# A whole graph-attention layer in raw Bass: pre-norm projection, score tables, split fp16 features and a bitmask fp8 attention pass, with hand-placed semaphores

A Trainium2 kernel in raw Bass, reviewed for correctness before it was run.

## The reference

~~~python
import numpy as np
import jax
import jax.numpy as jnp
def _softmax(x, axis=-1):
    return jax.nn.softmax(x, axis=axis)
def _gelu(x):
    return jax.nn.gelu(x, approximate=True)
def _silu(x):
    return jax.nn.silu(x)
def _sigmoid(x):
    return jax.nn.sigmoid(x)
def _layernorm(x, axis=-1, eps=1e-5):
    m = jnp.mean(x, axis=axis, keepdims=True)
    v = jnp.var(x, axis=axis, keepdims=True)
    return (x - m) / jnp.sqrt(v + eps)
def _scatter_add(tgt, idx, src, axis=0):
    return tgt.at[idx].add(src)
def _segment_sum(src, seg, n):
    return jax.ops.segment_sum(src, seg, n)
kernel_name = 'mk_adj_preln_d1_adj_512_c4a3c4'
def setup_inputs(seed: int = 0):
    np.random.seed(seed)
    _w = jnp.asarray
    def _rec_inputs():
        import jax
        import jax.numpy as jnp
        _gk = jax.random.key(seed)
        x = -0.0005963 + 1.001 * jax.random.normal(jax.random.fold_in(_gk, 1), (6144, 512), jnp.float32)
        _a = jax.random.bernoulli(jax.random.fold_in(_gk, 2), 0.00520833, (6144, 6144))
        _a = jnp.logical_or(_a, jnp.swapaxes(_a, -1, -2))
        _a = jnp.logical_or(_a, jnp.eye(6144, dtype=bool))
        adj = _a.astype(jnp.int32)
        return x, adj
    x, adj = _rec_inputs()
    def _L0_gnn_setup():
        import jax, jax.numpy as jnp
        import numpy as np
        N = 6144
        IN_FEATS = 512
        OUT_FEATS = 64
        NHEADS = 8
        ALPHA = 0.2
        NEG_BIG = -9000000000000000.0
        key = jax.random.key(seed)
        k_x, k_adj, k_w, k_a1, k_a2 = jax.random.split(key, 5)
        x = jax.random.normal(k_x, (N, IN_FEATS), dtype=jnp.float32)
        adj = jax.random.randint(k_adj, (N, N), 0, 2, dtype=jnp.int32)
        gain = 1.414
        bw = gain * np.sqrt(6.0 / (IN_FEATS + OUT_FEATS))
        W = jax.random.uniform(k_w, (NHEADS, IN_FEATS, OUT_FEATS), jnp.float32, -bw, bw)
        ba = gain * np.sqrt(6.0 / (OUT_FEATS + 1))
        a1 = jax.random.uniform(k_a1, (NHEADS, OUT_FEATS), jnp.float32, -ba, ba)
        a2 = jax.random.uniform(k_a2, (NHEADS, OUT_FEATS), jnp.float32, -ba, ba)
        return {'x': x, 'adj': adj, 'W': W, 'a1': a1, 'a2': a2}
    _L0_gnn_all = _L0_gnn_setup()
    _L0_gnn_in = {k: v for k, v in _L0_gnn_all.items() if k in ('W', 'a1', 'a2', )}
    del _L0_gnn_all
    return {
        "x": x,
        "adj": adj,
        "L0_gnn_W": _L0_gnn_in["W"],
        "L0_gnn_a1": _L0_gnn_in["a1"],
        "L0_gnn_a2": _L0_gnn_in["a2"],
    }
def reference(x, adj, L0_gnn_W, L0_gnn_a1, L0_gnn_a2):
    import jax
    import jax.numpy as jnp
    def _L0_gnn_ref(x, adj, W, a1, a2):
        import jax, jax.numpy as jnp
        import numpy as np
        N = 6144
        IN_FEATS = 512
        OUT_FEATS = 64
        NHEADS = 8
        ALPHA = 0.2
        NEG_BIG = -9000000000000000.0
        h = jnp.einsum('ni,hif->hnf', x, W)
        s1 = jnp.einsum('hnf,hf->hn', h, a1)
        s2 = jnp.einsum('hnf,hf->hn', h, a2)
        scores = jax.nn.leaky_relu(s1[:, :, None] + s2[:, None, :], negative_slope=ALPHA)
        scores = jnp.where(adj[None] > 0, scores, NEG_BIG)
        att = jax.nn.softmax(scores, axis=-1)
        out = jnp.einsum('hnm,hmf->hnf', att, h)
        out = jnp.transpose(out, (1, 0, 2)).reshape(N, NHEADS * OUT_FEATS)
        return jax.nn.elu(out)
    h = jnp.maximum(_layernorm(x, axis=-1), 0.0)
    x = x + _L0_gnn_ref(h, adj, L0_gnn_W, L0_gnn_a1, L0_gnn_a2)
    return x
_drawn_inputs = setup_inputs
def setup_inputs(seed=0):
    import zlib
    import numpy as np
    out = dict(_drawn_inputs(seed))
    spreads = {}
    factors = {}
    for name, (base, spread) in spreads.items():
        noise = np.random.default_rng([zlib.crc32(name.encode()), seed]).standard_normal(out[name].shape)
        drawn = base * np.exp(spread * noise) if base else spread * noise
        out[name] = jnp.asarray(drawn.astype(out[name].dtype))
    for name, factor in factors.items():
        out[name] = (out[name] * factor).astype(out[name].dtype)
    return out
~~~

## The kernel

A first version; none has passed the check yet.

The kernel normalises `x`, projects it with all eight heads' weights and keeps `s1`, `s2` and `h` on the chip. Meanwhile the integer adjacency is packed to bytes and transposed by DMA. Because leaky-relu splits each softmax weight into products of per-row and per-column factors, the N×N weights are built only as fp8 powers of two, by ANDing a sign compare, a pattern and the adjacency bytes. TensorE multiplies these by fp16 high and low parts of the scaled features, and GpSimd normalises, applies elu and adds the residual. Phases 1, 3 and 4 are double-buffered or ringed, with counting semaphores that start at the number of free slots.

~~~python
import concourse.bass as bass
from concourse import mybir
from contextlib import ExitStack
def gat_kernel(nc, x, adj, w, a1, a2, out):
    dt = mybir.dt
    f32, f16, bf16, f8, i32, i16, u8, i8 = (dt.float32, dt.float16, dt.bfloat16, dt.float8e5, dt.int32,
                                           dt.int16, dt.uint8, dt.int8)
    ALU = mybir.AluOpType
    ACT = mybir.ActivationFunctionType
    AX = mybir.AxisListType
    N, D = x.shape
    H, _, F = w.shape
    P = 128
    KC = D // P
    HF = H * F
    FE = F + 1
    NU = N // (2 * P)
    NT = 2 * NU
    BT = 8
    NB = NT // BT
    BN = BT * P
    NS = NB * H
    UG = 8
    G = NU // UG
    RING = 4
    PART = 2 * 2 * 2 * FE
    CH = 4
    AC = CH * 2 * P
    NAC = N // AC
    TOP = 0x78
    SLOPE = 0.2
    EPS = 1e-5
    SCRATCH = 32 * 1024
    PI = 6
    s1t_dram = nc.dram_tensor("s1t_dram", (H, N), f32).ap()
    parts_dram = nc.dram_tensor("parts_dram", (H, NU, P, PART), f16).ap()
    x_tiles = x.rearrange("(u j e) d -> u j e d", j=P, e=2)
    adj_tiles = adj.rearrange("(u j e) m -> u e j m", j=P, e=2)
    xb_tiles = x.rearrange("(b u j e) d -> b j u e d", u=BT // 2, j=P, e=2)
    out_tiles = out.rearrange("(b u j e) d -> b j u e d", u=BT // 2, j=P, e=2)
    with ExitStack() as ctx:
        def sb(name, shape, dtype):
            return ctx.enter_context(nc.sbuf_tensor(name, shape, dtype))
        def sem(name):
            return ctx.enter_context(nc.semaphore(name))
        def carve(region, at, shape, dtype, size):
            n = size
            for s in shape:
                n *= s
            piece = region[:, at:at + n].bitcast(dtype)
            if len(shape) > 1:
                names = "abcdef"[:len(shape)]
                piece = piece.rearrange(f"p ({' '.join(names)}) -> p {' '.join(names)}",
                                        **dict(zip(names, shape)))
            return piece, at + n
        AT_BYTES = 2 * NU * BN * 2
        arena = sb("arena", [P, AT_BYTES // 2 + NT * H * FE * 4], u8)
        adj_t, ring_at = carve(arena, 0, (2 * NU, BN), i16, 2)
        adj_t32, _ = carve(arena, 0, (2 * NU, BN // 2), i32, 4)
        hx, _ = carve(arena, AT_BYTES // 2, (NT, H, FE), f32, 4)
        parts, ring_at = carve(arena, ring_at, (2, CH, 2, 2, 2 * FE), f16, 2)
        s1b, ring_at = carve(arena, ring_at, (2, BN), f32, 4)
        cmp8, _ = carve(arena, ring_at, (RING, BN, 2), u8, 1)
        cmps, _ = carve(arena, ring_at, (RING, BN, 2), i8, 1)
        cmp32, ring_at = carve(arena, ring_at, (RING, BN // 2), i32, 4)
        b8, _ = carve(arena, ring_at, (RING, BN, 2), f8, 1)
        b32, ring_at = carve(arena, ring_at, (RING, BN // 2), i32, 4)
        c8, _ = carve(arena, ring_at, (RING, BN, 2), f8, 1)
        c32, ring_at = carve(arena, ring_at, (RING, BN // 2), i32, 4)
        sums, ring_at = carve(arena, ring_at, (BT, 2, FE), f32, 4)
        assert ring_at <= AT_BYTES // 2 + NT * H * FE * 4
        adj_in = sb("adj_in", [P, 2, AC], i32)
        mask = sb("mask", [P, N], u8)
        mask_units = mask[:, :].bitcast(bf16)
        neg_s2 = sb("neg_s2", [P, NT, H], f32)
        pattern = sb("pattern", [P, NU * H * 4], u8)
        pattern8 = pattern[:, :].bitcast(f8).rearrange("p (u h r e) -> p r e u h", h=H, r=2, e=2)
        pattern32 = pattern[:, :].bitcast(i32)
        coef = sb("coef", [P, H, NT, 2], f32)
        h_sum = sb("h_sum", [P, H, FE], f32)
        em = sb("em", [P, NT, H], f32)
        fm = sb("fm", [P, NT, H], f32)
        zero_col = sb("zero_col", [P, 1], f32)
        scratch = sb("scratch", [P, SCRATCH], u8)
        at = 0
        s_all, at = carve(scratch, at, (NT, 2 * H), f32, 4)
        h_colsum, at = carve(scratch, at, (HF,), f32, 4)
        keep = at
        xin, at = carve(scratch, at, (2, 2, D), f32, 4)
        w_sq, _ = carve(scratch, at, (KC, HF), f32, 4)
        hn_t, at = carve(scratch, at, (2, KC, 2, P), f32, 4)
        w_sb, at = carve(scratch, at, (KC, HF), f32, 4)
        v_sb, at = carve(scratch, at, (KC, 2 * H), f32, 4)
        assert at <= SCRATCH
        a_b, _ = carve(scratch, keep, (2, HF), f32, 4)
        wa, _ = carve(scratch, keep + 4096, (2, HF), f32, 4)
        at = keep
        temps = []
        for _ in range(5):
            tmp, at = carve(scratch, at, (NT, H), f32, 4)
            temps.append(tmp)
        scaled, at3 = carve(scratch, 0, (2, 2, H, FE), f32, 4)
        staged, at3 = carve(scratch, at3, (2, H, 2, 2, 2 * FE), f16, 2)
        assert at3 <= SCRATCH
        res, at4 = carve(scratch, 0, (BT, D), f32, 4)
        wsum, at4 = carve(scratch, at4, (BT, FE), f32, 4)
        fill, at4 = carve(scratch, at4, (BT, FE), f32, 4)
        att, at4 = carve(scratch, at4, (BT, F), f32, 4)
        attneg, at4 = carve(scratch, at4, (BT, F), f32, 4)
        attexp, at4 = carve(scratch, at4, (BT, F), f32, 4)
        empty, at4 = carve(scratch, at4, (BT,), f32, 4)
        inverse, at4 = carve(scratch, at4, (BT,), f32, 4)
        assert at4 <= SCRATCH
        ident = sb("ident", [P, P], f32)
        ones = ident
        small = sb("small", [P, 96], f32)
        stats = small[:, 0:12].rearrange("p (e s) -> p e s", e=2)
        mv = small[:, 12:16].rearrange("p (e s) -> p e s", e=2)
        sd, rstd, nmr = small[:, 16:18], small[:, 18:20], small[:, 20:22]
        m2p, m2, h_bound, cscale = (small[:, 24 + 8 * i:32 + 8 * i] for i in range(4))
        s1t_sb = sb("s1t_sb", [H, 2, 2 * P], f32)
        bank = [ctx.enter_context(nc.psum_tensor(f"bank{i}", [P, 512], f32)) for i in range(8)]
        HALF = 2 * FE
        passed = {kind: sem(f"passed_{kind}") for kind in ("sp", "act", "pe", "dve", "pool")}
        def own(engine, kind):
            engine.sem_inc(passed[kind], 1)
        def within(value, count):
            return nc.s_assert_within(value, 0, count - 1, skip_runtime_bounds_check_because=(
                "a shift of a loop's index, whose range is fixed, rounds down"))
        def halved(tile, count):
            return within(tile >> 1, count)
        def block_of(step):
            return within(step >> (H.bit_length() - 1), NB)
        def mask_chunk(slot, chunk):
            return nc.vector.tensor_scalar(mask[:, bass.ts(chunk, AC)], adj_in[:, slot, :], 0.0, float(TOP),
                                           ALU.is_gt, ALU.mult)
        def transpose_mask(sp, pairs, columns):
            return sp.dma_start_transpose(adj_t[:, pairs, columns].bitcast(bf16), mask_units)
        with ExitStack() as c1:
            def sem1(name):
                return c1.enter_context(nc.semaphore(name))
            setup = sem1("setup")
            consts = sem1("consts")
            loaded = sem1("loaded")
            wa_ready = sem1("wa_ready")
            wa_summed = sem1("wa_summed")
            x_ready = [sem1(f"x_ready{k}") for k in range(2)]
            stat_steps = sem1("stat_steps")
            sd_ready = sem1("sd_ready")
            norm_ready = sem1("norm_ready")
            hn_ready = sem1("hn_ready")
            hnt_psum = sem1("hnt_psum")
            hnt_dve = sem1("hnt_dve")
            hnt_act = sem1("hnt_act")
            h_psum = sem1("h_psum")
            h_copied = sem1("h_copied")
            s_psum = sem1("s_psum")
            s_copied = sem1("s_copied")
            st_psum = sem1("st_psum")
            st_copied = sem1("st_copied")
            st_stored = sem1("st_stored")
            colsum_done = sem1("colsum_done")
            adj1_ready = [sem1(f"adj1_ready{k}") for k in range(2)]
            mask1_ready = sem1("mask1_ready")
            tile1_moved = sem1("tile1_moved")
            block = c1.enter_context(nc.Block())
            def unit_chunks(i, k):
                return [(2 * i + k // 3, c, NAC * (2 * i + k // 3) + c) for c in (2 * (k % 3), 2 * (k % 3) + 1)]
            @block.sync
            def _(sp):
                for c in range(KC):
                    sp.dma_start(w_sb[:, c, :].rearrange("p (h f) -> p h f", f=F),
                                 w[:, c * P:(c + 1) * P, :].rearrange("h p f -> p h f")).then_inc(loaded, 16)
                sp.dma_start(a_b[:, 0, :], a1.rearrange("h f -> (h f)").partition_broadcast(P)).then_inc(loaded, 16)
                sp.dma_start(a_b[:, 1, :], a2.rearrange("h f -> (h f)").partition_broadcast(P)).then_inc(loaded, 16)
                sp.wait_ge(wa_summed, 2 * KC)
                with sp.Fori(0, NU // PI) as i:
                    for k in range(PI):
                        n = PI * i + k
                        sp.wait_ge(hnt_psum, 2 * n + 2)
                        sp.dma_start(xin[:, k % 2], x_tiles[bass.ds(n, 1)].rearrange("u j e d -> (u j) e d")).then_inc(
                            x_ready[k % 2], 16)
                        if k == 3:
                            sp.wait_ge(mask1_ready, 2 + NAC * (2 * i + 1))
                            own(nc.sync, "sp")
                            transpose_mask(nc.sync, slice(0, NU), bass.ds(2 * i * P, P)).then_inc(tile1_moved, 16)
                        for _, c, q in unit_chunks(i, k):
                            sp.wait_ge(mask1_ready, q + 1)
                            sp.dma_start(adj_in[:, c % 2], adj_tiles[bass.ds(i, 1), k // 3, :, c * AC:(c + 1) * AC]
                                         .rearrange("u j m -> (u j) m")).then_inc(adj1_ready[c % 2], 16)
                    sp.wait_ge(mask1_ready, 2 + NAC * (2 * i + 2))
                    own(nc.sync, "sp")
                    transpose_mask(nc.sync, slice(0, NU), bass.ds((2 * i + 1) * P, P)).then_inc(tile1_moved, 16)
                for c in range(NAC):
                    sp.wait_ge(mask1_ready, NAC * BT + c + 1)
                    sp.dma_start(adj_in[:, c % 2], adj_tiles[BT // 2, BT % 2, :, c * AC:(c + 1) * AC]).then_inc(
                        adj1_ready[c % 2], 16)
            @block.gpsimd
            def _(pool):
                nc.gpsimd.memset(ident[:], 0.0).then_inc(setup, 1)
                pool.wait_ge(setup, 1)
                nc.gpsimd.affine_select(out=ident[:], in_=ident[:], compare_op=ALU.not_equal, fill=1.0, base=0,
                                        pattern=[[-1, P]], channel_multiplier=1).then_inc(consts, 1)
                nc.gpsimd.memset(hx[:, :, :, F:FE], 1.0).then_inc(consts, 1)
                nc.gpsimd.memset(h_colsum, 0.0).then_inc(colsum_done, 1)
                colsum = h_colsum.rearrange("p (h f) -> p h f", f=F)
                with pool.Fori(0, NU // PI) as i:
                    for k in range(PI):
                        n = PI * i + k
                        for e in range(2):
                            pool.wait_ge(h_copied, 2 + 2 * n + e + 1)
                            pool.wait_ge(colsum_done, 2 * n + e + 1)
                            nc.gpsimd.tensor_tensor(colsum, colsum, hx[:, bass.ds(2 * n + e, 1), :, 0:F].rearrange(
                                "p t h f -> p (t h) f"), ALU.add).then_inc(colsum_done, 1)
            @block.vector
            def _(dve):
                nc.vector.sem_inc(mask1_ready, 2)
                nc.vector.sem_inc(hnt_dve, 1)
                nc.vector.sem_inc(s_copied, 1)
                nc.vector.sem_inc(tile1_moved, 16)
                nc.vector.memset(zero_col[:], 0.0).then_inc(consts, 1)
                dve.wait_ge(loaded, 16 * (KC + 2))
                for c in range(KC):
                    for a in range(2):
                        m = 2 * c + a
                        if m >= 2:
                            dve.wait_ge(wa_summed, m - 1)
                        nc.vector.tensor_tensor(wa[:, a, :], w_sb[:, c, :], a_b[:, a, :], ALU.mult).then_inc(
                            wa_ready, 1)
                        dve.wait_ge(wa_ready, m + 1)
                        nc.vector.tensor_reduce(v_sb[:, c, a * H:(a + 1) * H], wa[:, a, :].rearrange(
                            "p (h f) -> p h f", f=F), AX.X, ALU.add).then_inc(wa_summed, 1)
                def statistics(i, k):
                    n = PI * i + k
                    dve.wait_ge(x_ready[k % 2], 16 * (PI // 2 * i + k // 2 + 1))
                    for e in range(2):
                        nc.vector.bn_stats(stats[:, e, :], xin[:, k % 2, e, :]).then_inc(stat_steps, 1)
                    for e in range(2):
                        dve.wait_ge(stat_steps, 5 * n + 1 + e)
                        own(nc.vector, "dve")
                        nc.vector.bn_aggr(mv[:, e, :], stats[:, e, :]).then_inc(stat_steps, 1)
                    dve.wait_ge(stat_steps, 5 * n + 4)
                    nc.vector.tensor_scalar(sd, mv[:, :, 1], EPS, None, ALU.add).then_inc(stat_steps, 1)
                    dve.wait_ge(sd_ready, n + 1)
                    nc.vector.reciprocal(rstd, sd).then_inc(norm_ready, 1)
                    dve.wait_ge(norm_ready, 2 * n + 1)
                    nc.vector.scalar_tensor_tensor(out=nmr, in0=mv[:, :, 0], scalar=-1.0, in1=rstd,
                                                   op0=ALU.mult, op1=ALU.mult).then_inc(norm_ready, 1)
                with dve.Fori(0, NU // PI) as i:
                    statistics(i, 0)
                    for k in range(PI):
                        n = PI * i + k
                        dve.wait_ge(hnt_psum, 4 + 2 * n + 1)
                        dve.wait_ge(st_psum, n + 1)
                        nc.vector.tensor_copy(hn_t[:, k % 2, :, 0, :], bank[0][:, :].rearrange(
                            "p (c j) -> p c j", c=KC)).then_inc(hnt_dve, 1)
                        if k + 1 < PI:
                            statistics(i, k + 1)
                        for tile, c, q in unit_chunks(i, k):
                            dve.wait_ge(adj1_ready[c % 2], 16 * (NAC // 2 * tile + c // 2 + 1))
                            dve.wait_ge(tile1_moved, 16 * (tile + 1))
                            mask_chunk(c % 2, c).then_inc(mask1_ready, 1)
                        dve.wait_ge(s_psum, n + 1)
                        nc.vector.tensor_copy(s_all[:, bass.ds(2 * n, 2), :], bank[4][:, 0:4 * H].rearrange(
                            "p (e a) -> p e a", e=2)).then_inc(s_copied, 1)
                for c in range(NAC):
                    dve.wait_ge(adj1_ready[c % 2], 16 * (NAC // 2 * BT + c // 2 + 1))
                    dve.wait_ge(tile1_moved, 16 * (BT + 1))
                    mask_chunk(c % 2, c).then_inc(mask1_ready, 1)
            @block.scalar
            def _(act):
                nc.scalar.sem_inc(hnt_act, 1)
                nc.scalar.sem_inc(h_copied, 2)
                nc.scalar.sem_inc(st_copied, 1)
                nc.scalar.sem_inc(st_stored, 32)
                act.wait_ge(consts, 3)
                def normalise(i, k):
                    n = PI * i + k
                    act.wait_ge(stat_steps, 5 * n + 5)
                    nc.scalar.activation(sd, sd, ACT.Sqrt, bias=zero_col[:, 0:1]).then_inc(sd_ready, 1)
                    act.wait_ge(norm_ready, 2 * n + 2)
                    for e in range(2):
                        nc.scalar.activation(xin[:, k % 2, e, :], xin[:, k % 2, e, :], ACT.Relu,
                                             bias=nmr[:, e:e + 1], scale=rstd[:, e:e + 1]).then_inc(hn_ready, 1)
                with act.Fori(0, NU // PI) as i:
                    normalise(i, 0)
                    for k in range(PI):
                        n = PI * i + k
                        act.wait_ge(hnt_psum, 4 + 2 * n + 2)
                        act.wait_ge(st_psum, n + 1)
                        nc.scalar.copy(hn_t[:, k % 2, :, 1, :], bank[1][:, :].rearrange(
                            "p (c j) -> p c j", c=KC)).then_inc(hnt_act, 1)
                        if k + 1 < PI:
                            normalise(i, k + 1)
                        for e in range(2):
                            act.wait_ge(h_psum, 2 * n + e + 1)
                            nc.scalar.copy(hx[:, bass.ds(2 * n + e, 1), :, 0:F].rearrange("p t h f -> p (t h) f"),
                                           bank[2 + e][:, :].rearrange("p (h f) -> p h f", f=F)).then_inc(h_copied, 1)
                        act.wait_ge(st_psum, 2 + n + 1)
                        act.wait_ge(st_stored, 16 * (n + 1))
                        nc.scalar.copy(s1t_sb[:, k % 2, :], bank[5][0:H, 0:2 * P]).then_inc(st_copied, 1)
                        act.wait_ge(st_copied, n + 2)
                        own(nc.scalar, "act")
                        act.dma_start(s1t_dram[:, bass.ds(n * (2 * P), 2 * P)], s1t_sb[:, k % 2, :]).then_inc(
                            st_stored, 16)
                act.wait_ge(st_stored, 16 * (NU + 2))
            @block.tensor
            def _(pe):
                nc.tensor.sem_inc(hnt_psum, 4)
                nc.tensor.sem_inc(st_psum, 2)
                pe.wait_ge(consts, 3)
                pe.wait_ge(wa_summed, 2 * KC)
                def transposes(i, k):
                    n = PI * i + k
                    for e in range(2):
                        pe.wait_ge(hn_ready, 2 * n + e + 1)
                        pe.wait_ge(hnt_act if e else hnt_dve, n + 1)
                        for c in range(KC):
                            last = nc.tensor.transpose(bank[e][:, c * P:(c + 1) * P],
                                                       xin[:, k % 2, e, c * P:(c + 1) * P], ident[:])
                        last.then_inc(hnt_psum, 1)
                def products(i, k):
                    n = PI * i + k
                    pe.wait_ge(hnt_dve, n + 2)
                    pe.wait_ge(hnt_act, n + 2)
                    pe.wait_ge(s_copied, n + 1)
                    for e in range(2):
                        for c in range(KC):
                            last = nc.tensor.matmul(bank[4][:, e * 2 * H:(e + 1) * 2 * H], hn_t[:, k % 2, c, e, :],
                                                    v_sb[:, c, :], start=(c == 0), stop=(c == KC - 1))
                    last.then_inc(s_psum, 1)
                    for e in range(2):
                        pe.wait_ge(h_copied, 2 * n + e + 1)
                        for c in range(KC):
                            last = nc.tensor.matmul(bank[2 + e][:, :], hn_t[:, k % 2, c, e, :], w_sb[:, c, :],
                                                    start=(c == 0), stop=(c == KC - 1))
                        last.then_inc(h_psum, 1)
                    pe.wait_ge(st_copied, n + 1)
                    for c in range(KC):
                        last = nc.tensor.matmul(bank[5][0:H, 0:2 * P], v_sb[:, c, 0:H], hn_t[:, k % 2, c, :, :],
                                                start=(c == 0), stop=(c == KC - 1))
                    last.then_inc(st_psum, 1)
                with pe.Fori(0, NU // PI) as i:
                    transposes(i, 0)
                    for k in range(PI):
                        if k + 1 < PI:
                            transposes(i, k + 1)
                        products(i, k)
        with ExitStack() as c2:
            def sem2(name):
                return c2.enter_context(nc.semaphore(name))
            partial = sem2("partial")
            reduced = sem2("reduced")
            shifted = sem2("shifted")
            exps = sem2("exps")
            lengths = sem2("lengths")
            bounded = sem2("bounded")
            sums_psum = sem2("sums_psum")
            steps2 = sem2("steps2")
            block = c2.enter_context(nc.Block())
            s1_all = s_all[:, :, 0:H]
            s2_all = s_all[:, :, H:2 * H]
            e_exp, f_exp, tgt, pow2, inv2 = temps
            def over_tiles(col):
                return col[:, None, :].broadcast_to([P, NT, H])
            @block.tensor
            def _(pe):
                pe.wait_ge(partial, 3)
                for c in range(KC):
                    last = nc.tensor.matmul(bank[1][:, :], ones[:, :], w_sq[:, c, :], start=(c == 0),
                                            stop=(c == KC - 1))
                last.then_inc(sums_psum, 1)
                nc.tensor.matmul(bank[0][:, :], ones[:, :], h_colsum, start=True, stop=True).then_inc(sums_psum, 1)
            @block.gpsimd
            def _(pool):
                pool.wait_ge(partial, 1)
                nc.gpsimd.partition_all_reduce(m2, m2p, P, bass.bass_isa.ReduceOp.max).then_inc(reduced, 1)
            @block.scalar
            def _(act):
                act.wait_ge(lengths, 1)
                nc.scalar.activation(h_bound, h_bound, ACT.Sqrt, bias=zero_col[:, 0:1], scale=float(D)).then_inc(
                    bounded, 1)
                act.wait_ge(shifted, 1)
                nc.scalar.activation(f_exp, e_exp, ACT.Exp, bias=zero_col[:, 0:1], scale=SLOPE).then_inc(exps, 1)
                act.wait_ge(exps, 1)
                nc.scalar.activation(e_exp, e_exp, ACT.Exp, bias=zero_col[:, 0:1]).then_inc(exps, 1)
                act.wait_ge(shifted, 2)
                nc.scalar.activation(coef[:, :, :, 0].rearrange("p h t -> p t h"), pow2, ACT.Exp,
                                     bias=zero_col[:, 0:1]).then_inc(exps, 1)
                act.wait_ge(shifted, 3)
                nc.scalar.activation(coef[:, :, :, 1].rearrange("p h t -> p t h"), inv2, ACT.Exp,
                                     bias=zero_col[:, 0:1]).then_inc(exps, 1)
            @block.vector
            def _(dve):
                done = 0
                def step(instruction):
                    nonlocal done
                    done += 1
                    instruction.then_inc(steps2, 1)
                    dve.wait_ge(steps2, done)
                nc.vector.tensor_reduce(m2p, s2_all.rearrange("p t h -> p h t"), AX.X, ALU.max).then_inc(partial, 1)
                nc.vector.tensor_tensor(w_sq, w_sb, w_sb, ALU.mult).then_inc(partial, 1)
                nc.vector.memset(ones[:, :], 1.0).then_inc(partial, 1)
                nc.vector.tensor_scalar(neg_s2[:, :, :], s2_all, -1.0, None, ALU.mult)
                dve.wait_ge(sums_psum, 1)
                nc.vector.tensor_reduce(h_bound, bank[1][:, :].rearrange("p (h f) -> p h f", f=F), AX.X,
                                        ALU.max).then_inc(lengths, 1)
                dve.wait_ge(reduced, 1)
                nc.vector.tensor_tensor(e_exp, s2_all, over_tiles(m2), ALU.subtract).then_inc(shifted, 1)
                step(nc.vector.tensor_tensor(tgt, s1_all, over_tiles(m2), ALU.add))
                nc.vector.tensor_scalar(pow2, tgt, 1.0 - SLOPE, 0.0, ALU.mult, ALU.min).then_inc(shifted, 1)
                nc.vector.tensor_scalar(inv2, tgt, SLOPE - 1.0, 0.0, ALU.mult, ALU.min).then_inc(shifted, 1)
                dve.wait_ge(bounded, 1)
                step(nc.vector.tensor_scalar(cscale, h_bound, 1.0, None, ALU.max))
                step(nc.vector.reciprocal(cscale, cscale))
                step(nc.vector.tensor_scalar(cscale, cscale, 8192.0, None, ALU.mult))
                dve.wait_ge(exps, 4)
                nc.vector.tensor_tensor(fm[:, :, :], f_exp, over_tiles(cscale), ALU.mult)
                step(nc.vector.tensor_scalar(e_exp, e_exp, 32768.0, None, ALU.mult))
                step(nc.vector.tensor_scalar(pow2.bitcast(i32), e_exp.bitcast(i32), 0x7F000000, None,
                                             ALU.bitwise_and))
                step(nc.vector.tensor_scalar(pow2, pow2, 2.0 ** -13, None, ALU.max))
                step(nc.vector.reciprocal(inv2, pow2))
                step(nc.vector.tensor_tensor(e_exp, e_exp, inv2, ALU.mult))
                nc.vector.tensor_tensor(em[:, :, :], e_exp, over_tiles(cscale), ALU.mult)
                for r in range(2):
                    for e in range(2):
                        nc.vector.tensor_copy(pattern8[:, r, e], pow2.rearrange("p (u e) h -> p e u h", e=2)[:, e],
                                              saturate=False)
                dve.wait_ge(sums_psum, 2)
                nc.vector.memset(h_sum[:, :, F:FE], float(N))
                nc.vector.tensor_copy(h_sum[:, :, 0:F], bank[0][:, :].rearrange("p (h f) -> p h f", f=F))
        with ExitStack() as c3:
            def sem3(name):
                return c3.enter_context(nc.semaphore(name))
            scaled_ready = [sem3("e_scaled"), sem3("f_scaled")]
            high_ready = [sem3("e_high"), sem3("f_high")]
            low_ready = [sem3("e_low"), sem3("f_low")]
            parts_stored = [sem3(f"parts_stored{k}") for k in range(2)]
            block = c3.enter_context(nc.Block())
            def factor(of, u):
                return of[:, bass.ds(2 * u, 2), :, None].broadcast_to([P, 2, H, FE])
            def part(slot, which, low):
                return staged[:, slot, :, :, which, low * FE:(low + 1) * FE].rearrange("p h e f -> p e h f")
            @block.gpsimd
            def _(pool):
                nc.gpsimd.sem_inc(scaled_ready[1], 1)
                with pool.Fori(0, NU) as u:
                    pool.wait_ge(low_ready[1], u + 1)
                    nc.gpsimd.tensor_tensor(scaled[:, 1], hx[:, bass.ds(2 * u, 2)], factor(fm, u), ALU.mult).then_inc(
                        scaled_ready[1], 1)
            @block.vector
            def _(dve):
                for which in range(2):
                    nc.vector.sem_inc(low_ready[which], 1)
                with dve.Fori(0, NU // 2) as i:
                    for k in range(2):
                        u = 2 * i + k
                        dve.wait_ge(low_ready[0], u + 1)
                        nc.vector.tensor_tensor(scaled[:, 0], hx[:, bass.ds(2 * u, 2)], factor(em, u),
                                                ALU.mult).then_inc(scaled_ready[0], 1)
                        for which in (1, 0):
                            dve.wait_ge(high_ready[which], u + 1)
                            nc.vector.tensor_tensor(part(k, which, 1), scaled[:, which], part(k, which, 0),
                                                    ALU.subtract).then_inc(low_ready[which], 1)
            @block.scalar
            def _(act):
                for k in range(2):
                    nc.scalar.sem_inc(parts_stored[k], 16)
                with act.Fori(0, NU // 2) as i:
                    for k in range(2):
                        u = 2 * i + k
                        act.wait_ge(parts_stored[k], 16 * (i + 1))
                        for which, before in ((1, 1), (0, 0)):
                            act.wait_ge(scaled_ready[which], u + 1 + before)
                            nc.scalar.copy(part(k, which, 0), scaled[:, which]).then_inc(high_ready[which], 1)
            @block.sync
            def _(sp):
                with sp.Fori(0, NU // 2) as i:
                    for k in range(2):
                        u = 2 * i + k
                        for which in range(2):
                            sp.wait_ge(low_ready[which], u + 2)
                        sp.dma_start(parts_dram[:, bass.ds(u, 1)].rearrange("h u p c -> p (h u) c"),
                                     staged[:, k].rearrange("p h e x c -> p h (e x c)")).then_inc(parts_stored[k], 16)
                for k in range(2):
                    sp.wait_ge(parts_stored[k], 16 * (NU // 2 + 1))
        s1_ready = sem("s1_ready")
        parts_ready = [sem(f"parts_ready{j}") for j in range(2)]
        adj_ready = [sem(f"adj_ready{j}") for j in range(2)]
        mask_ready = sem("mask_ready")
        tile_moved = sem("tile_moved")
        cmp_act = sem("cmp_act")
        cmp_dve = sem("cmp_dve")
        b_ready = sem("b_ready")
        c_ready = sem("c_ready")
        pair_done = sem("pair_done")
        sums_ready = sem("sums_ready")
        sums_taken = sem("sums_taken")
        wsum_ready = sem("wsum_ready")
        inverse_ready = sem("inverse_ready")
        att_ready = sem("att_ready")
        exp_ready = sem("exp_ready")
        pool_steps = sem("pool_steps")
        res_loaded = sem("res_loaded")
        res_stored = sem("res_stored")
        block = ctx.enter_context(nc.Block())
        PD0 = 2 * CH
        MASKED = NS - BT - 1
        MOVED = NS - BT
        DVE_CMP = (1, 4, 7)
        MASK_AT = (5, 7)
        ACT_N = 2 * UG - len(DVE_CMP)
        def act_count(k):
            return 2 * (k + 1) - sum(d <= k for d in DVE_CMP)
        def dve_count(k):
            return sum(d <= k for d in DVE_CMP)
        @block.sync
        def _(sp):
            sp.dma_start(s1b[:, 0, :], s1t_dram[0, 0:BN].partition_broadcast(P)).then_inc(s1_ready, 16)
            def step(s, with_adj, moves, with_s1):
                if with_s1:
                    sp.wait_ge(c_ready, RING + NU * s)
                    sp.wait_ge(s1_ready, 16 * (s + 1))
                    own(nc.sync, "sp")
                    nxt = s + 1
                    sp.dma_start(s1b[:, bass.ds(nxt & 1, 1), :].rearrange("p a n -> p (a n)"),
                                 s1t_dram[bass.ds(nxt & (H - 1), 1), bass.ds(block_of(nxt) * BN, BN)].rearrange(
                                     "a n -> (a n)").partition_broadcast(P)).then_inc(s1_ready, 16)
                def group(g):
                    for j in range(2):
                        sp.wait_ge(pair_done, UG * (G * s + g) + CH * j + CH)
                        own(nc.sync, "sp")
                        sp.dma_start(parts[:, j].rearrange("p u e x c -> p u (e x c)"),
                                     parts_dram[bass.ds(s & (H - 1), 1), bass.ds(UG * g + CH * j, CH)].rearrange(
                                         "h u p c -> p (h u) c")).then_inc(parts_ready[j], 16)
                        if with_adj:
                            sp.wait_ge(mask_ready, NAC + NAC * s + 2 * g + j - 1)
                            own(nc.sync, "sp")
                            tile = s + BT + 1
                            sp.dma_start(adj_in[:, j], adj_tiles[bass.ds(halved(tile, NT // 2), 1),
                                         bass.ds(tile & 1, 1), :, bass.ds((2 * g + j) * AC, AC)].rearrange(
                                             "u e j m -> (u e j) m")).then_inc(adj_ready[j], 16)
                group(0)
                if moves:
                    sp.wait_ge(mask_ready, NAC * (s + 1))
                    sp.wait_ge(c_ready, RING + NU * s)
                    own(nc.sync, "sp")
                    half = (block_of(s) + 1) & 1
                    transpose_mask(nc.sync, bass.ds(half * NU, NU), bass.ds((s & (BT - 1)) * P, P)).then_inc(
                        tile_moved, 16)
                with sp.Fori(1, G) as g:
                    group(g)
            with sp.Fori(0, MASKED) as s:
                step(s, True, True, True)
            step(MASKED, False, True, True)
            with sp.Fori(MOVED, NS - 1) as s:
                step(s, False, False, True)
            step(NS - 1, False, False, False)
        @block.scalar
        def _(act):
            def compare(s, g, k):
                act.wait_ge(c_ready, NU * s + UG * g + k + 1)
                for e in range(2):
                    if e == 0 or k not in DVE_CMP:
                        nc.scalar.activation(
                            cmps[:, k % RING, :, e], s1b[:, bass.ds(s & 1, 1), :].rearrange("p a n -> p (a n)"),
                            ACT.Sign, bias=neg_s2[:, bass.ds((UG * g + k) * 2 + e, 1), bass.ds(s & (H - 1), 1)]
                            .rearrange("p a b -> p (a b)"), scale=-1.0).then_inc(cmp_act, 1)
            def exponent(n):
                act.wait_ge(att_ready, n)
                nc.scalar.activation(attexp, attneg, ACT.Exp, bias=zero_col[:, 0:1]).then_inc(exp_ready, 1)
            def step(s):
                act.wait_ge(s1_ready, 16 * (s + 1))
                with act.Fori(0, G) as g:
                    for k in range(UG):
                        compare(s, g, k)
            step(0)
            with act.Fori(1, NS) as s:
                step(s)
                exponent(s)
            exponent(NS)
        @block.vector
        def _(dve):
            nc.vector.sem_inc(c_ready, RING)
            nc.vector.sem_inc(mask_ready, NAC)
            nc.vector.sem_inc(sums_ready, 8)
            nc.vector.sem_inc(tile_moved, 16)
            def pair(s, g, k):
                now = UG * (G * s + g) + k
                slot = k % RING
                if k in DVE_CMP:
                    nc.vector.tensor_scalar(cmp8[:, slot, :, 1], s1b[:, bass.ds(s & 1, 1), :].rearrange(
                        "p a n -> p (a n)"), neg_s2[:, bass.ds((UG * g + k) * 2 + 1, 1),
                                                    bass.ds(s & (H - 1), 1)].rearrange("p a b -> p (a b)"), 255.0,
                        ALU.is_gt, ALU.mult).then_inc(cmp_dve, 1)
                    dve.wait_ge(cmp_dve, len(DVE_CMP) * (G * s + g) + dve_count(k))
                dve.wait_ge(cmp_act, ACT_N * (G * s + g) + act_count(k))
                dve.wait_ge(pair_done, PD0 - RING + now + 1)
                half = block_of(s) & 1
                adjacency = adj_t32[:, bass.ds(half * NU + UG * g + k, 1), :].rearrange("p a n -> p (a n)")
                nc.vector.scalar_tensor_tensor(
                    out=b32[:, slot, :], in0=cmp32[:, slot, :],
                    scalar=pattern32[:, bass.ds((UG * g + k) * H + (s & (H - 1)), 1)], in1=adjacency,
                    op0=ALU.bitwise_and, op1=ALU.bitwise_and).then_inc(b_ready, 1)
                nc.vector.scalar_tensor_tensor(
                    out=c32[:, slot, :], in0=cmp32[:, slot, :], scalar=-1, in1=adjacency,
                    op0=ALU.bitwise_xor, op1=ALU.bitwise_and).then_inc(c_ready, 1)
            def take_sums(s):
                dve.wait_ge(pair_done, PD0 + NU * s)
                dve.wait_ge(sums_taken, s)
                for t in range(BT):
                    nc.vector.tensor_reduce(sums[:, t], bank[t][:, 0:2 * HALF].rearrange(
                        "p (x l f) -> p x f l", x=2, l=2), AX.X, ALU.add).then_inc(sums_ready, 1)
            def invert(n):
                dve.wait_ge(wsum_ready, n)
                nc.vector.reciprocal(inverse, wsum[:, :, F]).then_inc(inverse_ready, 1)
            def next_mask(s, g, j):
                dve.wait_ge(adj_ready[j], 16 * (G * s + g + 1))
                dve.wait_ge(tile_moved, 16 * (s + 2))
                mask_chunk(j, 2 * g + j).then_inc(mask_ready, 1)
            def step(s, masks, moved, before):
                dve.wait_ge(s1_ready, 16 * (s + 1))
                dve.wait_ge(tile_moved, 16 * (moved + 1))
                for k in range(UG):
                    pair(s, 0, k)
                    if k == 2 and before:
                        take_sums(s)
                    if masks and k in MASK_AT:
                        next_mask(s, 0, MASK_AT.index(k))
                if before:
                    invert(s)
                with dve.Fori(1, G) as g:
                    for k in range(UG):
                        pair(s, g, k)
                        if masks and k in MASK_AT:
                            next_mask(s, g, MASK_AT.index(k))
            step(0, True, 0, False)
            with dve.Fori(1, MASKED) as s:
                step(s, True, s, True)
            step(MASKED, False, MASKED, True)
            with dve.Fori(MOVED, NS) as s:
                step(s, False, MOVED, True)
            take_sums(NS)
            invert(NS)
        @block.tensor
        def _(pe):
            nc.tensor.sem_inc(pair_done, PD0)
            def step(s):
                def group(g, first, final):
                    for k in range(UG):
                        now = UG * (G * s + g) + k
                        if k % CH == 0:
                            pe.wait_ge(parts_ready[k // CH], 16 * (G * s + g + 1))
                        pe.wait_ge(b_ready, now + 1)
                        pe.wait_ge(c_ready, RING + now + 1)
                        own(nc.tensor, "pe")
                        for e in range(2):
                            for t in range(BT):
                                if first and k == 0 and e == 0:
                                    pe.wait_ge(sums_ready, 8 * s + t + 1)
                                    own(nc.tensor, "pe")
                                for which, of in enumerate((b8, c8)):
                                    last = nc.tensor.matmul(
                                        bank[t][:, which * HALF:(which + 1) * HALF],
                                        of[:, k % RING, t * P:(t + 1) * P, e], parts[:, k // CH, k % CH, e, which, :],
                                        start=(first and k == 0 and e == 0 and which == 0),
                                        stop=(final and k == UG - 1 and e == 1 and which == 1),
                                        skip_group_check=True)
                        last.then_inc(pair_done, 1)
                group(0, True, False)
                with pe.Fori(1, G) as g:
                    group(g, False, False)
            with pe.Fori(0, NS) as s:
                step(s)
        @block.gpsimd
        def _(pool):
            nc.gpsimd.sem_inc(sums_taken, 1)
            STEPS = 7
            sums_flat = sums.rearrange("p t x f -> p (t x) f")
            with pool.Fori(0, NB) as b:
                pool.dma_start(res.rearrange("p (u e) d -> p u (e d)", e=2),
                               xb_tiles[bass.ds(b, 1)].rearrange("b j u e d -> (b j) u (e d)")).then_inc(
                                   res_loaded, 16)
                with pool.Fori(0, H) as h:
                    s = H * b + h
                    base = STEPS * s
                    def after(n):
                        pool.wait_ge(pool_steps, base + n)
                    pool.wait_ge(sums_ready, 8 + 8 * (s + 1))
                    nc.gpsimd.tensor_tensor(sums_flat, sums_flat, coef[:, bass.ds(h, 1), bass.ds(BT * b, BT), :]
                                            .rearrange("p a t x -> p (a t x)")[:, :, None].broadcast_to(
                                                [P, 2 * BT, FE]), ALU.mult).then_inc(pool_steps, 1)
                    after(1)
                    nc.gpsimd.tensor_tensor(wsum, sums[:, :, 0, :], sums[:, :, 1, :], ALU.add).then_inc(
                        pool_steps, 1)
                    after(2)
                    own(nc.gpsimd, "pool")
                    nc.gpsimd.tensor_scalar(empty, wsum[:, :, F], 0.0, None, ALU.is_equal).then_inc(sums_taken, 1)
                    pool.wait_ge(sums_taken, s + 2)
                    nc.gpsimd.tensor_tensor(fill, h_sum[:, bass.ds(h, 1), :].broadcast_to([P, BT, FE]),
                                            empty[:, :, None].broadcast_to([P, BT, FE]), ALU.mult).then_inc(
                                                pool_steps, 1)
                    after(3)
                    nc.gpsimd.tensor_tensor(wsum, wsum, fill, ALU.add).then_inc(wsum_ready, 1)
                    pool.wait_ge(inverse_ready, s + 1)
                    nc.gpsimd.tensor_tensor(att, wsum[:, :, 0:F], inverse[:, :, None].broadcast_to([P, BT, F]),
                                            ALU.mult).then_inc(pool_steps, 1)
                    after(4)
                    own(nc.gpsimd, "pool")
                    nc.gpsimd.tensor_scalar(attneg, att, 0.0, None, ALU.min).then_inc(att_ready, 1)
                    nc.gpsimd.tensor_scalar(att, att, 0.0, -1.0, ALU.max, ALU.add).then_inc(pool_steps, 1)
                    after(5)
                    pool.wait_ge(exp_ready, s + 1)
                    nc.gpsimd.tensor_tensor(att, att, attexp, ALU.add).then_inc(pool_steps, 1)
                    after(6)
                    pool.wait_ge(res_loaded, 16 * (b + 1))
                    cols = res[:, :, bass.ds(h * F, F)]
                    nc.gpsimd.tensor_tensor(cols, cols, att, ALU.add).then_inc(pool_steps, 1)
                    after(7)
                pool.dma_start(out_tiles[bass.ds(b, 1)].rearrange("b j u e d -> (b j) u (e d)"),
                               res.rearrange("p (u e) d -> p u (e d)", e=2)).then_inc(res_stored, 16)
                pool.wait_ge(res_stored, 16 * (b + 1))
_INS = ["x", "adj", "L0_gnn_W", "L0_gnn_a1", "L0_gnn_a2"]
def kernel(**inputs):
    import numpy as _np
    import concourse.bacc as _bacc
    from concourse import mybir as _mybir
    from concourse.bass_utils import run_bass_kernel_spmd as _run
    nc = _bacc.Bacc("TRN2", target_bir_lowering=False, num_devices=1)
    arrays, args = {}, []
    for name in _INS:
        a = _np.ascontiguousarray(inputs[name])
        arrays[f"in_{name}"] = a
        args.append(nc.dram_tensor(f"in_{name}", a.shape, _mybir.dt.from_np(a.dtype), kind="ExternalInput").ap())
    shape = arrays["in_x"].shape
    args.append(nc.dram_tensor("out_0", shape, _mybir.dt.float32, kind="ExternalOutput").ap())
    gat_kernel(nc, *args)
    r = _run(nc, [arrays], core_ids=[0])
    return r.results[0]["out_0"]
~~~

## The check

The check is the build for the chip, then a run in the instruction-level simulator with its race detector on. The run must end, and the outputs must be finite and agree with the reference within bounds. The ways it can end:

A. it passes
B. a data race: two accesses to the same memory (SBUF, PSUM or DRAM) that nothing orders, a PSUM bank conflict among them
C. a semaphore race: a wait that different increments can meet, or an increment or clear that is not ordered with a wait and can change what the wait sees
D. deadlock or hang: instructions wait on each other for ever, whether the build finds the cycle, the simulator stops, or the run times out
E. NaN or inf turns up in an output or on the way
F. wrong values: finite, but they differ from the reference by more than the check allows
G. a read of memory that was never written or still holds another tile's data, or an access out of bounds
H. the build refuses the kernel: no space, an operand or instruction that the hardware rules do not allow, or a check of the builder such as low-precision accumulation
I. the chip stops the program with an error

## The review, before the run

**Space.** The arena is 148,992 bytes and all SBUF about 209,600 per partition, under the roughly 208 KiB usable. The carves fit: phase 1 scratch ends at 29,952, phase 3 at 24,960 and phase 4 at 26,752 of 32,768. `hx` shares bytes with the second half of `adj_t`, which is first written in phase 4.

**Phase 1, loads.**
- `xin`: the wait `hnt_psum >= 2n+2`, with 4 given at the start, means the transposes of n-2 are done. `x_ready` is one semaphore per slot.
- `adj_in`: `mask1_ready >= q+1` with 2 given frees chunk q-2. `adj1_ready` is per slot.
- `mask`: `tile1_moved >= 16*(tile+1)` keeps a single transpose in flight.
- SP issues x(3) before its `k == 3` wait, so DVE's `statistics(i, 3)` cannot deadlock with it.

**Phase 1, PSUM.** `hnt_dve`, `hnt_act`, `s_copied`, `h_copied` and `st_copied` all count correctly against their initial credits. The e=1 group in bank 4 clears flags but not e=0's data.

**Phase 1, the s1 store (least trust).** `s1t_sb` has two slots but one semaphore. ACT gives `st_stored` 32, then for each n runs `act.wait_ge(st_stored, 16 * (n + 1))`, the copy into slot `k % 2`, and a DMA that adds 16.
- At n=2 the wait is 48. DMAs 0 and 1 have both been issued, and nothing has waited for either: the waits at n=0 and n=1 (16 and 32) are met by the credit alone.
- The one increment of 16 that is needed can therefore come from DMA 1, or partly from each, the latter while DMA 0 is still reading slot 0.
- The same holds at every later n, with n-2 and n-1 outstanding.
- The Trainium skill's page on DMA bandwidth and descriptors warns of exactly this: completion is not FIFO per issuing engine, and two DMAs in flight on one semaphore can fill each other's count.
- With eight partitions, k is 8, so half of each DMA's 16 is posted at once, before any data moves.

Every comparable place is guarded. `parts_stored` has one semaphore per slot, `parts_ready` and `adj_ready` likewise, and SP waits on `s1_ready` before it issues the next `s1b` load. In simulated time the store probably lands long before, so values would be right; an ordering check need not accept that.

**Phase 2.** `partial`, `shifted`, `exps` and `steps2` each have one ordered producer. ACT's four exponentials finish before DVE reuses `pow2` and `inv2`. Masking with 0x7F000000 leaves odd powers of two, whose fp8e5 bytes lie inside 0x78; the clamp 2^-13 is 0x08. `cscale` bounds the fp16 parts by 32768.

**Phase 3.** `low_ready`, `high_ready` and `scaled_ready` count correctly, and each staged slot has its own store semaphore.

**Phase 4.**
- Ring: `pair_done >= now+5` with 8 given means pair now-4 is done. ACT's `c_ready` wait is the same distance. ACT issues 13 compares per group, matching `ACT_N`.
- ACT and DVE write alternate bytes of one `cmp` slot without order. The bytes are disjoint, so only a coarse range check would object.
- Banks: PE waits `sums_ready >= 8s+t+1` per bank, and DVE waits for the whole previous step. `start` is set once per bank; the second column range finds clear bits and overwrites.
- Transposes: `c_ready >= 4+24s` frees the other half. 40 moves match `MOVED`, and 39 mask steps match `MASKED`.
- `take_sums` runs after pair 2, which needs no PE work from the current step; no cycle with `sums_taken`, `wsum_ready` or `exp_ready`.
- DVE's 16 for `tile_moved` comes after its `mask_ready` credit, so the first transpose is not ordered after it. DVE's own first wait is already met, so this is harmless.

**Layout and numerics.** Node u*256+2j+e maps alike in `x_tiles`, the byte pairs of `mask_units`, `s1t_dram` columns and `out_tiles`. Sign +1, 0 and -1 give correct bytes under `& 0x78`. Self-loops keep denominators positive.

**Builder risks.** The three-dimensional transpose output, fp8 with fp16 in one matmul, and merging size-one dimensions in `rearrange` cannot be confirmed here.

A 0.20, B 0.09, C 0.42, D 0.04, E 0.01, F 0.07, G 0.03, H 0.13, I 0.01

Forecast: C.

## The result

The version failed with a semaphore race.

~~~text
SemaphoreRace: Activation (I-1088) waits for semaphore $125 st_stored >= 48, which can be met by Activation (I-987) (incremented it to 48) and also by Activation (I-1041) (incremented it to 64): on hardware the wait may pass after either.
~~~

## The repair

A later version passed the same check. Against the failing version:

~~~diff
--- before.py
+++ after.py
@@ -158,7 +158,7 @@
             s_copied = sem1("s_copied")
             st_psum = sem1("st_psum")
             st_copied = sem1("st_copied")
-            st_stored = sem1("st_stored")
+            st_stored = [sem1(f"st_stored{k}") for k in range(2)]
             colsum_done = sem1("colsum_done")
             adj1_ready = [sem1(f"adj1_ready{k}") for k in range(2)]
             mask1_ready = sem1("mask1_ready")
@@ -272,7 +272,8 @@
                 nc.scalar.sem_inc(hnt_act, 1)
                 nc.scalar.sem_inc(h_copied, 2)
                 nc.scalar.sem_inc(st_copied, 1)
-                nc.scalar.sem_inc(st_stored, 32)
+                for k in range(2):
+                    nc.scalar.sem_inc(st_stored[k], 16)
                 act.wait_ge(consts, 3)
                 def normalise(i, k):
                     n = PI * i + k
@@ -297,13 +298,14 @@
                             nc.scalar.copy(hx[:, bass.ds(2 * n + e, 1), :, 0:F].rearrange("p t h f -> p (t h) f"),
                                            bank[2 + e][:, :].rearrange("p (h f) -> p h f", f=F)).then_inc(h_copied, 1)
                         act.wait_ge(st_psum, 2 + n + 1)
-                        act.wait_ge(st_stored, 16 * (n + 1))
+                        act.wait_ge(st_stored[k % 2], 16 * (PI // 2 * i + k // 2 + 1))
                         nc.scalar.copy(s1t_sb[:, k % 2, :], bank[5][0:H, 0:2 * P]).then_inc(st_copied, 1)
                         act.wait_ge(st_copied, n + 2)
                         own(nc.scalar, "act")
                         act.dma_start(s1t_dram[:, bass.ds(n * (2 * P), 2 * P)], s1t_sb[:, k % 2, :]).then_inc(
-                            st_stored, 16)
-                act.wait_ge(st_stored, 16 * (NU + 2))
+                            st_stored[k % 2], 16)
+                for k in range(2):
+                    act.wait_ge(st_stored[k], 16 * (NU // 2 + 1))
             @block.tensor
             def _(pe):
                 nc.tensor.sem_inc(hnt_psum, 4)
~~~

## Why

**The fault.** ACT stages each unit's transposed `s1` in `s1t_sb`, which has two slots, and stores it to `s1t_dram` by DMA. The slot alternates with `k % 2`, but both slots' stores count on the single semaphore `st_stored`. Three lines set the arithmetic:

- `nc.scalar.sem_inc(st_stored, 32)` gives credit for two free slots.
- `act.wait_ge(st_stored, 16 * (n + 1))` guards the copy into the slot.
- The `act.dma_start` at the end of the unit adds 16 on completion.

**The count.** For n=0 the wait is 16 and for n=1 it is 32. The credit alone meets both, so ACT issues DMA 0 and DMA 1 without waiting for either. For n=2 the wait is 48, and the copy behind it overwrites slot 0, which DMA 0 reads.

The intended order is that DMA 0 lifts the value from 32 to 48. But 16 from DMA 1 alone also gives 48. So does any mix of the two that adds up to 16.

The message states this. The wait for 48 is the n=2 wait. I-987, which raised the semaphore to 48, is the k=0 store of the first trip. I-1041, which raised it to 64, is the k=1 store. No wait orders the first store's increment before the second's.

Later units have the same defect. Before the wait for n, n stores have been issued and the full count would be 32 + 16n. The wait asks for 16 less than that, so any one store's worth may be missing, and n-2 is as good a candidate as n-1.

No other line closes the gap. `act.wait_ge(st_copied, n + 2)` orders the copy before its own DMA, not an earlier DMA before the copy. The last wait, `16 * (NU + 2)` = 416 = 32 + 24*16, needs every store, so readers of `s1t_dram` do follow all the stores. The exposure is the reuse of the slot.

**The repair.** `st_stored` becomes a list of two semaphores, each given 16. The wait becomes `act.wait_ge(st_stored[k % 2], 16 * (PI // 2 * i + k // 2 + 1))`, and the DMA adds to `st_stored[k % 2]`.

With `PI` = 6, slot `k % 2` has had 3i + k//2 earlier stores when unit (i, k) begins. The full count on its semaphore is then 16 + 16*(3i + k//2), exactly the value waited for. At k=2 of the first trip that is 32, and only DMA 0 can supply it. The next store on that semaphore is issued by ACT itself, after the wait. At most one store per semaphore is therefore outstanding, and every wait needs the full count.

The closing loop waits for `16 * (NU // 2 + 1)` = 208 = 16 + 12*16 on each, which keeps the old guarantee for readers.

This is a cure, not a silencing: the copy is now really ordered after the store that read its slot. Every changed line belongs to the split. The rest of the kernel is unchanged and passed, so nothing else needed mending for this check.

A smaller edit would keep one semaphore and wait for `16 * (n + 2)`. That demands every store issued so far and gives up the overlap of two stores (not run).

**Not settled.** The failing run does not show whether any slot was overwritten early or what the outputs would have been.

## On a chip

It could do silent harm on a chip: if the wait passes early, ACT overwrites a slot that a store is still reading, and `s1t_dram` gets another unit's `s1` values. This rests on the Trainium skill's page on DMA bandwidth and descriptors, which says that completion is not FIFO per issuing engine and reports stale data on trn2 when two DMAs in flight shared a semaphore. That page also says an HWDGE DMA on k engines posts 16 - k at once; if these eight-row patterns give k = 8, the first two stores post 8 + 8, and 32 + 16 = 48 is met before any data need have moved, though how often a store is really that late is not shown.

## The review in hindsight

The review named the cause and chose the right letter. The deciding step was to write down which DMAs could be outstanding at the n=2 wait: "the waits at n=0 and n=1 (16 and 32) are met by the credit alone", so the 16 still needed "can therefore come from DMA 1, or partly from each". DMAs 0 and 1 are the increments to 48 and 64 in the message. Setting `st_stored` beside `parts_stored`, `parts_ready` and `adj_ready`, which have one semaphore per slot, showed it as the exception.

One step stopped short. It noted that "half of each DMA's 16 is posted at once" but did not add the halves: 8 + 8 on top of 32 is already 48. That sum would have made the danger on a chip plainer than "an ordering check need not accept that".

The doubts listed under builder risks were closed, for this check, by the later version, which left those lines unchanged and passed.

## What to carry to other kernels

When a ring of buffers is guarded by DMA completions, write down for each wait the total of all increments that may have been issued by then. If the wait asks for less than that total, any outstanding DMA whose issuer did not first wait for the counted ones can make up the count, not just the one that used the slot. Give each slot its own semaphore, as the repair here does and the Trainium skill advises, and check that the value waited for equals the credit plus the increments of every store issued on that slot before the wait. A starting credit that covers several slots on one semaphore that DMAs increment is a sign to look for.
